# Reordering of the last group's tail on the scalar, vector and tensor engines: probability transposes, context, projection and label stage

A Trainium2 kernel in raw Bass, reviewed for correctness before it was run.

## The reference

~~~python
import numpy as np
import jax
import jax.numpy as jnp
def _softmax(x, axis=-1):
    return jax.nn.softmax(x, axis=axis)
def _gelu(x):
    return jax.nn.gelu(x, approximate=True)
def _silu(x):
    return jax.nn.silu(x)
def _sigmoid(x):
    return jax.nn.sigmoid(x)
def _layernorm(x, axis=-1, eps=1e-05):
    m = jnp.mean(x, axis=axis, keepdims=True)
    v = jnp.var(x, axis=axis, keepdims=True)
    return (x - m) / jnp.sqrt(v + eps)
def _scatter_add(tgt, idx, src, axis=0):
    return tgt.at[idx].add(src)
def _segment_sum(src, seg, n):
    return jax.ops.segment_sum(src, seg, n)
kernel_name = 'mk_adaln_attn_ffn_d1_seqx_r8_f1234f'
def setup_inputs(seed: int=0):
    np.random.seed(seed)
    _w = jnp.asarray
    def _rec_inputs():
        import jax
        import jax.numpy as jnp
        _rk = jax.random.key(seed)
        x = -0.000125 + 0.9999 * jax.random.normal(jax.random.fold_in(_rk, 1), (32, 32, 512), jnp.float32)
        _lenS = 32 - jax.random.randint(jax.random.fold_in(_rk, 7), (32,), 0, max(1, 32 // 4) + 1, jnp.int32)
        _lenS2 = 32 - jax.random.randint(jax.random.fold_in(_rk, 8), (32,), 0, max(1, 32 // 4) + 1, jnp.int32)
        itok_B_0_23 = jax.random.randint(jax.random.fold_in(_rk, 11), (32,), 0, 24, jnp.int32)
        itok_B_0_2 = jax.random.randint(jax.random.fold_in(_rk, 12), (32,), 0, 3, jnp.int32)
        return (x, itok_B_0_23, itok_B_0_2)
    x, itok_B_0_23, itok_B_0_2 = _rec_inputs()
    def _L0_cond_setup():
        import jax, jax.numpy as jnp
        import numpy as np
        R = 16
        ALPHA = 32
        SCALING = ALPHA / R
        SLOTS = 32
        IN_F = 512
        OUT_F = 512
        B, T = (8, 128)
        key = jax.random.key(seed)
        k1, k2, k3, k4, k5, k6 = jax.random.split(key, 6)
        x = jax.random.normal(k1, (B, T, IN_F), dtype=jnp.float32)
        adapter_mapping = jax.random.randint(k2, (B,), 0, SLOTS, dtype=jnp.int32)
        W = jax.random.normal(k3, (OUT_F, IN_F), dtype=jnp.float32) * 0.02
        b = jax.random.normal(k4, (OUT_F,), dtype=jnp.float32) * 0.02
        lora_As = jax.random.normal(k5, (SLOTS, IN_F, R), dtype=jnp.float32) * 0.02
        lora_Bs = jax.random.normal(k6, (SLOTS, R, OUT_F), dtype=jnp.float32) * 0.02
        return {'x': x, 'adapter_mapping': adapter_mapping, 'W': W, 'b': b, 'lora_As': lora_As, 'lora_Bs': lora_Bs}
    _L0_cond_all = _L0_cond_setup()
    _L0_cond_in = {k: v for k, v in _L0_cond_all.items() if k in ('W', 'b', 'lora_As', 'lora_Bs')}
    del _L0_cond_all
    def _L0_attn_setup():
        import jax, jax.numpy as jnp
        import numpy as np
        D_IN = 512
        D_OUT = 512
        HEADS = 32
        KV_GROUPS = 8
        HEAD_DIM = D_OUT // HEADS
        GROUP_SIZE = HEADS // KV_GROUPS
        CONTEXT_LEN = 512
        ROPE_BASE = 10000.0
        BATCH, TOKENS = (1, 256)
        def _rope_tables(context_length, head_dim, theta_base):
            inv_freq = 1.0 / theta_base ** (np.arange(0, head_dim, 2)[:head_dim // 2].astype(np.float32) / head_dim)
            pos = np.arange(context_length, dtype=np.float32)
            angles = pos[:, None] * inv_freq[None, :]
            angles = np.concatenate([angles, angles], axis=1)
            return (jnp.asarray(np.cos(angles), jnp.float32), jnp.asarray(np.sin(angles), jnp.float32))
        def _apply_rope(x, cos, sin):
            hd = x.shape[-1]
            x1, x2 = (x[..., :hd // 2], x[..., hd // 2:])
            rotated = jnp.concatenate([-x2, x1], axis=-1)
            return x * cos + rotated * sin
        key = jax.random.key(seed)
        kx, kq, kk, kv, ko = jax.random.split(key, 5)
        s = 0.02
        x = jax.random.normal(kx, (BATCH, TOKENS, D_IN), jnp.float32)
        Wq = jax.random.normal(kq, (D_IN, D_OUT), jnp.float32) * s
        Wk = jax.random.normal(kk, (D_IN, KV_GROUPS * HEAD_DIM), jnp.float32) * s
        Wv = jax.random.normal(kv, (D_IN, KV_GROUPS * HEAD_DIM), jnp.float32) * s
        Wo = jax.random.normal(ko, (D_OUT, D_OUT), jnp.float32) * s
        cos, sin = _rope_tables(CONTEXT_LEN, HEAD_DIM, ROPE_BASE)
        return {'x': x, 'Wq': Wq, 'Wk': Wk, 'Wv': Wv, 'Wo': Wo, 'cos': cos, 'sin': sin}
    _L0_attn_all = _L0_attn_setup()
    _L0_attn_in = {k: v for k, v in _L0_attn_all.items() if k in ('Wq', 'Wk', 'Wv', 'Wo', 'cos', 'sin')}
    del _L0_attn_all
    def _L0_cond2_setup():
        import jax, jax.numpy as jnp
        import numpy as np
        B, S, D_IN, D_OUT = (4, 256, 512, 512)
        R, NUM_LABELERS = (32, 5)
        LORA_SCALING = 16 / 32
        key = jax.random.key(seed)
        k1, k2, k3, k4, k5 = jax.random.split(key, 5)
        x = jax.random.normal(k1, (B, S, D_IN), dtype=jnp.float32)
        labeler_index = jax.random.randint(k2, (B,), 0, NUM_LABELERS, dtype=jnp.int64)
        W = jax.random.normal(k3, (D_OUT, D_IN), dtype=jnp.float32) * 0.02
        lora_A = jax.random.normal(k4, (NUM_LABELERS, D_IN, R), dtype=jnp.float32) * 0.02
        lora_B_w = jax.random.normal(k5, (D_OUT, R), dtype=jnp.float32) * 0.02
        return {'x': x, 'labeler_index': labeler_index, 'W': W, 'lora_A': lora_A, 'lora_B_w': lora_B_w}
    _L0_cond2_all = _L0_cond2_setup()
    _L0_cond2_in = {k: v for k, v in _L0_cond2_all.items() if k in ('W', 'lora_A', 'lora_B_w')}
    del _L0_cond2_all
    def _L0_ffn_setup():
        import jax, jax.numpy as jnp
        import numpy as np
        LORA_SCALE = 16.0 / jnp.sqrt(16.0)
        TOP_K = 2
        key = jax.random.key(seed)
        k1, k2, k3, k4 = jax.random.split(key, 4)
        B_, S, D, O, E, R = (4, 256, 512, 512, 4, 16)
        x = jax.random.normal(k1, (B_, S, D), dtype=jnp.float32)
        router_w = jax.random.normal(k2, (E, D), dtype=jnp.float32) * 0.02
        A = jax.random.normal(k3, (E, R, D), dtype=jnp.float32) * 0.02
        B = jax.random.normal(k4, (O,), dtype=jnp.float32)
        B = jax.random.normal(k4, (E, O, R), dtype=jnp.float32) * 0.02
        return {'x': x, 'router_w': router_w, 'A': A, 'B': B}
    _L0_ffn_all = _L0_ffn_setup()
    _L0_ffn_in = {k: v for k, v in _L0_ffn_all.items() if k in ('router_w', 'A', 'B')}
    del _L0_ffn_all
    return {'x': x, 'itok_B_0_23': itok_B_0_23, 'itok_B_0_2': itok_B_0_2, 'L0_cond_W': _L0_cond_in['W'], 'L0_cond_b': _L0_cond_in['b'], 'L0_cond_lora_As': _L0_cond_in['lora_As'], 'L0_cond_lora_Bs': _L0_cond_in['lora_Bs'], 'L0_attn_Wq': _L0_attn_in['Wq'], 'L0_attn_Wk': _L0_attn_in['Wk'], 'L0_attn_Wv': _L0_attn_in['Wv'], 'L0_attn_Wo': _L0_attn_in['Wo'], 'L0_attn_cos': _L0_attn_in['cos'], 'L0_attn_sin': _L0_attn_in['sin'], 'L0_cond2_W': _L0_cond2_in['W'], 'L0_cond2_lora_A': _L0_cond2_in['lora_A'], 'L0_cond2_lora_B_w': _L0_cond2_in['lora_B_w'], 'L0_ffn_router_w': _L0_ffn_in['router_w'], 'L0_ffn_A': _L0_ffn_in['A'], 'L0_ffn_B': _L0_ffn_in['B']}
def reference(x, itok_B_0_23, itok_B_0_2, L0_cond_W, L0_cond_b, L0_cond_lora_As, L0_cond_lora_Bs, L0_attn_Wq, L0_attn_Wk, L0_attn_Wv, L0_attn_Wo, L0_attn_cos, L0_attn_sin, L0_cond2_W, L0_cond2_lora_A, L0_cond2_lora_B_w, L0_ffn_router_w, L0_ffn_A, L0_ffn_B):
    import jax
    import jax.numpy as jnp
    def _L0_cond_ref(x, adapter_mapping, W, b, lora_As, lora_Bs):
        import jax, jax.numpy as jnp
        import numpy as np
        R = 16
        ALPHA = 32
        SCALING = ALPHA / R
        SLOTS = 32
        IN_F = 512
        OUT_F = 512
        B, T = (8, 128)
        base_out = jnp.einsum('bti,oi->bto', x, W) + b
        A = lora_As[adapter_mapping]
        Bm = lora_Bs[adapter_mapping]
        lora_h = jnp.einsum('bti,bir->btr', x, A)
        lora_out = jnp.einsum('btr,bro->bto', lora_h, Bm)
        return base_out + lora_out * SCALING
    def _L0_attn_ref(x, Wq, Wk, Wv, Wo, cos, sin):
        import jax, jax.numpy as jnp
        import numpy as np
        D_IN = 512
        D_OUT = 512
        HEADS = 32
        KV_GROUPS = 8
        HEAD_DIM = D_OUT // HEADS
        GROUP_SIZE = HEADS // KV_GROUPS
        CONTEXT_LEN = 512
        ROPE_BASE = 10000.0
        BATCH, TOKENS = (1, 256)
        def _rope_tables(context_length, head_dim, theta_base):
            inv_freq = 1.0 / theta_base ** (np.arange(0, head_dim, 2)[:head_dim // 2].astype(np.float32) / head_dim)
            pos = np.arange(context_length, dtype=np.float32)
            angles = pos[:, None] * inv_freq[None, :]
            angles = np.concatenate([angles, angles], axis=1)
            return (jnp.asarray(np.cos(angles), jnp.float32), jnp.asarray(np.sin(angles), jnp.float32))
        def _apply_rope(x, cos, sin):
            hd = x.shape[-1]
            x1, x2 = (x[..., :hd // 2], x[..., hd // 2:])
            rotated = jnp.concatenate([-x2, x1], axis=-1)
            return x * cos + rotated * sin
        B, T, _ = x.shape
        q = (x @ Wq).reshape(B, T, HEADS, HEAD_DIM).transpose(0, 2, 1, 3)
        k = (x @ Wk).reshape(B, T, KV_GROUPS, HEAD_DIM).transpose(0, 2, 1, 3)
        v = (x @ Wv).reshape(B, T, KV_GROUPS, HEAD_DIM).transpose(0, 2, 1, 3)
        cos_t, sin_t = (cos[:T], sin[:T])
        q = _apply_rope(q, cos_t, sin_t)
        k = _apply_rope(k, cos_t, sin_t)
        qg = q.reshape(B, KV_GROUPS, GROUP_SIZE, T, HEAD_DIM)
        scores = jnp.einsum('bgptd,bgsd->bgpts', qg, k)
        causal = jnp.triu(jnp.ones((T, T), bool), k=1)
        scores = jnp.where(causal, -jnp.inf, scores)
        weights = jax.nn.softmax(scores / jnp.sqrt(jnp.float32(HEAD_DIM)), axis=-1)
        ctx = jnp.einsum('bgpts,bgsd->bgptd', weights, v)
        ctx = ctx.reshape(B, HEADS, T, HEAD_DIM).transpose(0, 2, 1, 3).reshape(B, T, D_OUT)
        return ctx @ Wo
    def _L0_cond2_ref(x, labeler_index, W, lora_A, lora_B_w):
        import jax, jax.numpy as jnp
        import numpy as np
        B, S, D_IN, D_OUT = (4, 256, 512, 512)
        R, NUM_LABELERS = (32, 5)
        LORA_SCALING = 16 / 32
        base = jnp.einsum('bsi,oi->bso', x, W)
        labelers_A = lora_A[labeler_index]
        low = jnp.einsum('bsi,bir->bsr', x, labelers_A)
        delta = jnp.einsum('bsr,or->bso', low, lora_B_w) * LORA_SCALING
        return base + delta
    def _L0_ffn_ref(x, router_w, A, B):
        import jax, jax.numpy as jnp
        import numpy as np
        LORA_SCALE = 16.0 / jnp.sqrt(16.0)
        TOP_K = 2
        D = x.shape[-1]
        flat = x.reshape(-1, D)
        logits = flat @ router_w.T
        topk_vals, topk_idx = jax.lax.top_k(logits, TOP_K)
        sparse = jnp.full_like(logits, -jnp.inf)
        rows = jnp.arange(logits.shape[0])[:, None]
        sparse = sparse.at[rows, topk_idx].set(topk_vals)
        gates = jax.nn.softmax(sparse, axis=-1)
        mid = jnp.einsum('tf,erf->ter', flat, A)
        all_deltas = jnp.einsum('ter,eor->teo', mid, B) * LORA_SCALE
        delta = jnp.einsum('te,teo->to', gates, all_deltas)
        return delta.reshape(*x.shape[:-1], -1)
    x = x + _L0_attn_ref(_L0_cond_ref(x, itok_B_0_23, L0_cond_W, L0_cond_b, L0_cond_lora_As, L0_cond_lora_Bs), L0_attn_Wq, L0_attn_Wk, L0_attn_Wv, L0_attn_Wo, L0_attn_cos, L0_attn_sin)
    x = x + _L0_ffn_ref(_L0_cond2_ref(x, itok_B_0_2, L0_cond2_W, L0_cond2_lora_A, L0_cond2_lora_B_w), L0_ffn_router_w, L0_ffn_A, L0_ffn_B)
    return x
_drawn_inputs = setup_inputs
def setup_inputs(seed=0):
    import zlib
    import numpy as np
    out = dict(_drawn_inputs(seed))
    spreads = {}
    factors = {'L0_cond_b': 8.0,
     'L0_cond_lora_As': 8.0,
     'L0_cond_lora_Bs': 8.0,
     'L0_attn_Wq': 8.0,
     'L0_attn_Wk': 8.0,
     'L0_attn_cos': 8.0,
     'L0_attn_sin': 8.0,
     'L0_cond2_lora_A': 7.624,
     'L0_cond2_lora_B_w': 7.707}
    for name, (base, spread) in spreads.items():
        noise = np.random.default_rng([zlib.crc32(name.encode()), seed]).standard_normal(out[name].shape)
        drawn = base * np.exp(spread * noise) if base else spread * noise
        out[name] = jnp.asarray(drawn.astype(out[name].dtype))
    for name, factor in factors.items():
        out[name] = (out[name] * factor).astype(out[name].dtype)
    return out
~~~

## The kernel before

This version passed the check below.

Parts that the change does not touch are left out, as marked.

~~~python
from contextlib import ExitStack
import numpy as np
import concourse.bass as bass
from concourse import mybir
F32 = mybir.dt.float32
F32R = mybir.dt.float32r
I32 = mybir.dt.int32
ALU = mybir.AluOpType
ACT = mybir.ActivationFunctionType
AX = mybir.AxisListType
P = 128
B, T, D = 32, 32, 512
KT = D // P
G = 4
SEQ = B // G
TOK = SEQ * T
TT = TOK // P
HD, NG, PH = 16, 8, 4
R1, R2 = 16, 32
SLOTS, LABELS = 32, 5
E, R = 4, 16
EW = E * R + E
PAIRS = SEQ // 2
NEG = -3.0e38
STEPS = 9
POOL_SLOTS = 3
C_ID, C_ROT, C_CAUSAL, C_KG, C_SLOT, C_LABEL, C_VG, C_TRI, C_N = 0, 128, 256, 288, 296, 304, 308, 324, 356
# ... lines 28 to 45 left out
def program(nc, x, slot_ids, label_ids, cW, cb, lA, lB, wq, wk, wv, wo, cos, sin, w2, a2, bw, rw, fA, fB, consts, out):
    ctx = ExitStack()
    with ctx:
        def sb(name, shape, dt=F32):
            return ctx.enter_context(nc.sbuf_tensor(name, shape, dt))
        def sem(name):
            return ctx.enter_context(nc.semaphore(name))
        K = sb("K", [P, C_N])
# ... lines 54 to 56 left out
        WT = [sb(f"WT{i}", [P, KT, D], F32R) for i in "hl"]
# ... lines 58 to 67 left out
        RA = sb("RA", [EW, D])
        RAT = sb("RAT", [P, KT, EW])
        RT = sb("RT", [P, KT, EW])
# ... lines 71 to 73 left out
        BT = sb("BT", [E * R, D])
# ... lines 75 to 77 left out
        CS = sb("CS", [P, 2, T])
# ... lines 79 to 99 left out
        PT = sb("PT", [P, 2, 2, 2, P])
# ... lines 101 to 118 left out
        bank = [ctx.enter_context(nc.psum_tensor(f"bank{i}", [P, 512], F32)) for i in range(8)]
        FR, SMALL, SC, PTB, CTX, OUT = bank[0:2], bank[2], bank[3:5], bank[5], bank[6], bank[7]
        TB = [OUT, PTB]
        LB = SC
# ... lines 123 to 217 left out
        def _(act):
# ... lines 219 to 223 left out
            def lay_adapters(g):
# ... lines 225 to 229 left out
                copy(A1[0][:].rearrange("p k s r -> p s k r"), A1n[:]).then_inc(a1_laid, 1)
            def lay_labels(g):
                act.wait_ge(d_a2, 16 * SEQ * (g + 1))
                if not (isinstance(g, int) and g == 0):
                    act.wait_ge(low_ps, TT * g)
                copy(A2[:].rearrange("p k s r -> p s k r"), A2n[:]).then_inc(a2_laid, 1)
            def x_cols(g):
                for h in range(2):
                    act.wait_ge(xT_ps, 2 * g + h + 1)
                    copy(xT[0][:, 2 * h:2 * h + 2].rearrange("p k t -> p (k t)"), FR[h][:]).then_inc(xT_sb, 1)
            def y_cols(g, h):
                act.wait_ge(y_ps, 2 * g + h + 1)
                for c in (2 * h, 2 * h + 1):
                    nc.scalar.activation(yT[:, c, :], FR[h][:, (c % 2) * TOK:(c % 2 + 1) * TOK], ACT.Identity,
                                         bias=bias[:, c:c + 1]).then_inc(y_sb, 1)
            def q_cols(g, h):
                act.wait_ge(q_ps, 2 * g + h + 1)
                copy(qk[:, 2 * h:2 * h + 2].rearrange("p k t -> p (k t)"), FR[h][:]).then_inc(q_sb, 1)
            def kv_cols(g):
                act.wait_ge(kv_ps, g + 1)
                copy(qk[:, PH, :], SMALL[:, 0:TOK]).then_inc(kv_sb, 1)
                copy(v[:].rearrange("p t n -> p (t n)"), SMALL[:, TOK:2 * TOK]).then_inc(kv_sb, 1)
            def exp(g, j):
                act.wait_ge(shifted, PAIRS * g + j + 1)
                nc.scalar.activation(ex[:, j].rearrange("p a b -> p (a b)"), sm[:, j % 2].rearrange("p a b -> p (a b)"),
                                     ACT.Exp, scale=HD ** -0.5).then_inc(exped, 1)
            def pt_copy(g, j, src=PTB):
                act.wait_ge(pt_ps, PAIRS * g + j + 1)
                copy(PT[:, j % 2].rearrange("p a b c -> p (a b c)"), src[:]).then_inc(pt_sb, 1)
            def ctx_copy(g, j, src=CTX):
                act.wait_ge(ctx_ps, PAIRS * g + j + 1)
                copy(cT[0][:, :, 2 * j:2 * j + 2, :].rearrange("p h s t -> p s h t"),
                     src[:, 0:2 * P].rearrange("p (s h t) -> p s h t", s=2, h=PH)).then_inc(ctx_sb, 1)
            def x1_cols(g, t, tb=TB):
                act.wait_ge(x1T_ps, TT * g + t + 1)
                copy(x1T[:, t].rearrange("p k n -> p (k n)"), tb[t][:]).then_inc(x1T_sb, 1)
            def gate_exp(g, t=None):
                n, ts = (0, slice(0, TT)) if t is None else (t, slice(t, t + 1))
                act.wait_ge(g_step, STEPS * (g + n) + 4)
                nc.scalar.activation(le[:, ts].rearrange("p t e -> p (t e)"), lm[:, ts].rearrange("p t e -> p (t e)"),
                                     ACT.Exp).then_inc(g_exp, 1)
            def mgT_copy(g, t=None, tb=TB):
                for t in range(TT) if t is None else (t,):
                    act.wait_ge(mgT_ps, TT * g + t + 1)
                    copy(mgT[:, t], tb[t][0:E * R, 0:P]).then_inc(mgT_sb, 1)
            def both(a, b, first=False):
                lay_adapters(a)
                x_cols(a)
                exp(b, 0)
                exp(b, 1)
                if not first:
                    gate_exp(b - 1)
                y_cols(a, 0)
                if not first:
                    mgT_copy(b - 1)
                y_cols(a, 1)
                pt_copy(b, 0)
                ctx_copy(b, 0)
                pt_copy(b, 1)
                exp(b, 2)
                q_cols(a, 0)
                ctx_copy(b, 1)
                exp(b, 3)
                pt_copy(b, 2)
                lay_labels(b)
                q_cols(a, 1)
                ctx_copy(b, 2)
                pt_copy(b, 3)
                kv_cols(a)
                ctx_copy(b, 3)
                x1_cols(b, 0)
                x1_cols(b, 1)
            act.wait_ge(zeroed, 1)
            nc.scalar.activation(gs[:], mg[:, 0, 0:TT], ACT.Exp)
            act.dma_start(Wqn[:], wq.rearrange("(c p) n -> p c n", p=P)).then_inc(d_q, 16)
            x_cols(0)
            for k in range(KT):
                act.wait_ge(WT_ps, k + 1)
                copy(WT[0][:, k], bank[3 + k][:]).then_inc(WT_h, 1)
            lay_adapters(0)
            act.wait_ge(RAT_ps, 1)
            copy(RAT[:].rearrange("p c n -> p (c n)"), OUT[:, 0:KT * EW]).then_inc(RAT_sb, 1)
            act.wait_ge(d_b, 16)
            y_cols(0, 0)
            y_cols(0, 1)
            act.wait_ge(RT_ps, 1)
            copy(RT[:].rearrange("p c n -> p (c n)"), PTB[:, 0:KT * EW]).then_inc(RT_sb, 1)
            q_cols(0, 0)
            q_cols(0, 1)
            kv_cols(0)
            act.wait_ge(C4_ps, 1)
            copy(C4[:], OUT[:, 0:EW]).then_inc(C4_sb, 1)
            act.wait_ge(BT_ps, 1)
            nc.scalar.mul(BT[:].rearrange("q (p k) -> q k p", k=KT),
                          CTX[0:E * R].rearrange("q (k p) -> q k p", k=KT), 4.0).then_inc(BT_sb, 1)
            act.wait_ge(d_o, 16 * NG)
            for h in range(PH):
                copy(Wo[0][:, h], Won[:, h]).then_inc(Wo_h, 1)
            both(1, 0, first=True)
            with act.Fori(1, G - 1) as g:
                both(g + 1, g)
            b = G - 1
            exp(b, 0)
            exp(b, 1)
            pt_copy(b, 0, FR[0])
            exp(b, 2)
            ctx_copy(b, 0, CTX)
            pt_copy(b, 1, FR[1])
            ctx_copy(b, 1, SMALL)
            exp(b, 3)
            lay_labels(b)
            pt_copy(b, 2, FR[0])
            gate_exp(b - 1)
            ctx_copy(b, 2, CTX)
            pt_copy(b, 3, FR[1])
            ctx_copy(b, 3, SMALL)
            mgT_copy(b - 1)
            x1_cols(b, 0, LB)
            x1_cols(b, 1, LB)
            gate_exp(b, 0)
            mgT_copy(b, 0, LB)
            gate_exp(b, 1)
            mgT_copy(b, 1, LB)
        @block.gpsimd
        def _(pool):
            def adapters_rest(g):
                pool.wait_ge(a1_laid, g + 1)
                if not (isinstance(g, int) and g == 0):
                    pool.wait_ge(h_ps, g)
                nc.gpsimd.tensor_tensor(A1[1][:].rearrange("p k s r -> p s k r"), A1n[:],
                                        A1[0][:].bitcast(F32).rearrange("p k s r -> p s k r"), ALU.subtract).then_inc(A1_l, 1)
            def norm(g, j):
                pool.wait_ge(recip, PAIRS * g + j + 1)
                nc.gpsimd.tensor_tensor(ex[:, j], ex[:, j],
                                        ri[:, j, :, None].broadcast_to((P, 2 * NG, T)), ALU.mult).then_inc(normed, 1)
            def shift(g, j):
                pool.wait_ge(maxed, PAIRS * g + j + 1)
                nc.gpsimd.tensor_tensor(sm[:, j % 2], sm[:, j % 2], mx[:, j, :, None].broadcast_to((P, 2 * NG, T)),
                                        ALU.subtract).then_inc(shifted, 1)
            def times_cos(dst, src, n):
                return nc.gpsimd.tensor_tensor(dst, src, CS[:, 0, None, :].broadcast_to((P, n, T)), ALU.mult)
            def q_times_cos(g, h):
                pool.wait_ge(q_sb, 2 * g + h + 1)
                s = slice(2 * h, 2 * h + 2)
                times_cos(qkc[:, s].rearrange("p h (s t) -> p (h s) t", t=T),
                          qk[:, s].rearrange("p h (s t) -> p (h s) t", t=T), 2 * SEQ).then_inc(q_cos, 1)
            def k_times_cos(g):
                pool.wait_ge(kv_sb, 2 * g + 1)
                times_cos(qkc[:, PH].rearrange("p (s t) -> p s t", t=T),
                          qk[:, PH].rearrange("p (s t) -> p s t", t=T), SEQ).then_inc(k_cos, 1)
            def k_sum(g):
                pool.wait_ge(k_sin, g + 1)
                pool.wait_ge(k_cos, g + 1)
                nc.gpsimd.tensor_tensor(kr[:], qkc[:, PH], qks[:, PH], ALU.add).then_inc(k_rope, 1)
            def q_sum(g, h):
                pool.wait_ge(q_sin, 2 * g + h + 1)
                pool.wait_ge(q_cos, 2 * g + h + 1)
                s = slice(2 * h, 2 * h + 2)
                nc.gpsimd.tensor_tensor(qr[:, :, s, :].rearrange("p s h t -> p h s t"),
                                        qkc[:, s].rearrange("p h (s t) -> p h s t", t=T),
                                        qks[:, s].rearrange("p h (s t) -> p h s t", t=T), ALU.add).then_inc(q_rope, 1)
            def k_blocks(g, j):
                if j == 0:
                    pool.wait_ge(k_rope, g + 1)
                for s in (2 * j, 2 * j + 1):
                    i = nc.gpsimd.tensor_tensor(Kbd[:, s], kr[:, None, T * s:T * (s + 1)].broadcast_to((P, NG, T)),
                                                K[:, C_KG:C_KG + NG, None].broadcast_to((P, NG, T)), ALU.mult)
                i.then_inc(kbd_sb, 1)
            def rope(g):
                k_sum(g)
                k_blocks(g, 0)
                q_sum(g, 0)
                q_sum(g, 1)
                for j in range(1, PAIRS):
                    k_blocks(g, j)
            pool.wait_ge(d_ids, 32)
            load_slots(pool, 0, range(POOL_SLOTS), d_slot_pool)
            adapters_rest(0)
            pool.wait_ge(CS_sb, 1)
            q_times_cos(0, 0)
            k_times_cos(0)
            rope(0)
            with pool.Fori(0, G - 1) as g:
                adapters_rest(g + 1)
                norm(g, 0)
                norm(g, 1)
                norm(g, 2)
                norm(g, 3)
                q_times_cos(g + 1, 0)
                q_times_cos(g + 1, 1)
                k_times_cos(g + 1)
                rope(g + 1)
            b = G - 1
            shift(b, 1)
            norm(b, 0)
            shift(b, 2)
            norm(b, 1)
            shift(b, 3)
            norm(b, 2)
            norm(b, 3)
        @block.vector
        def _(dve):
            V = nc.vector
            def x_rest(g):
                for h in range(2):
                    dve.wait_ge(xT_sb, 2 * g + h + 1)
                    V.tensor_tensor(xT[1][:, 2 * h:2 * h + 2].rearrange("p k t -> p (k t)"), FR[h][:],
                                    xT[0][:, 2 * h:2 * h + 2].bitcast(F32).rearrange("p k t -> p (k t)"),
                                    ALU.subtract).then_inc(xT_l, 1)
            def y_split(g, h):
                for c in (2 * h, 2 * h + 1):
                    dve.wait_ge(y_sb, KT * g + c + 1)
                    V.tensor_copy(yS[0][:, c], yT[:, c]).then_inc(yT_h, 1)
                    dve.wait_ge(yT_h, KT * g + c + 1)
                    V.tensor_tensor(yS[1][:, c], yT[:, c], yS[0][:, c].bitcast(F32), ALU.subtract).then_inc(yT_l, 1)
            def ctx_rest(g, j, src=CTX):
# ... lines 446 to 460 left out
            def shift(g, j):
                mask_max(g, j)
                dve.wait_ge(maxed, PAIRS * g + j + 1)
                V.tensor_tensor(sm[:, j % 2], sm[:, j % 2], mx[:, j, :, None].broadcast_to((P, 2 * NG, T)),
                                ALU.subtract).then_inc(shifted, 1)
            def sums(g, j):
                dve.wait_ge(exped, PAIRS * g + j + 1)
                V.tensor_reduce(su[:, j], ex[:, j], AX.X, ALU.add).then_inc(summed, 1)
# ... lines 469 to 476 left out
            def q_times_sin(g, h):
                dve.wait_ge(rotq_ps, 2 * g + h + 1)
                times_sin(qks[:, 2 * h:2 * h + 2].rearrange("p h (s t) -> p (h s) t", t=T),
                          FR[h][:].rearrange("p (a t) -> p a t", t=T), 2 * SEQ).then_inc(q_sin, 1)
            def v_blocks(g, t):
                dve.wait_ge(vr_ps, TT * g + t + 1)
# ... lines 483 to 515 left out
                after(3)
                step(V.tensor_tensor(above[:, ts], above[:, ts], K[:, None, C_TRI:C_TRI + 2 * E * E].rearrange(
                    "p a (e c j) -> p a e c j", e=E, c=2).broadcast_to((P, nt, E, 2, E)), ALU.mult))
                after(5)
                step(V.tensor_reduce(rk[:, ts], above[:, ts].rearrange("p t e c j -> p t e (c j)"), AX.X, ALU.add))
                after(6)
                dve.wait_ge(g_exp, g + n + 1)
                step(V.scalar_tensor_tensor(out=gw[:, ts], in0=rk[:, ts], scalar=1.5, in1=le[:, ts],
                                            op0=ALU.is_lt, op1=ALU.mult))
                after(7)
                step(V.tensor_reduce(gs[:, ts], gw[:, ts], AX.X, ALU.add))
                after(8)
                step(V.reciprocal(gr[:, ts], gs[:, ts]))
                after(9)
                for t in tiles:
                    V.scalar_tensor_tensor(out=mg[:, t, 0:E * R].rearrange("p (e r) -> p e r", e=E),
                                           in0=mid[:, t, 0:E * R].rearrange("p (e r) -> p e r", e=E), scalar=gr[:, t:t + 1],
                                           in1=gw[:, t, :, None].broadcast_to((P, E, R)), op0=ALU.mult,
                                           op1=ALU.mult).then_inc(g_mid, 1)
            def finish(g, order=(1, 0), tb=TB, dst=None):
                for n, t in enumerate(order):
                    dve.wait_ge(dl_ps, TT * g + n + 1)
                    V.tensor_tensor((dst or x1)[:, t], tb[t][:], (dst or x1)[:, t], ALU.add).then_inc(fin_sb, 1)
            def both(a, b, first=False):
                x_rest(a)
                if first:
                    shift(b, 0)
                shift(b, 1)
                sums(b, 0)
                adapter_mask(a)
                if not first:
                    gates(b - 1)
                y_split(a, 0)
                sums(b, 1)
                if not first:
                    finish(b - 1)
                y_split(a, 1)
                shift(b, 2)
                ctx_rest(b, 0)
                sums(b, 2)
                shift(b, 3)
                ctx_rest(b, 1)
                sums(b, 3)
                if first:
                    for h in range(PH):
                        dve.wait_ge(Wo_h, h + 1)
                        V.tensor_tensor(Wo[1][:, h], Won[:, h], Wo[0][:, h].bitcast(F32), ALU.subtract).then_inc(Wo_l, 1)
                ctx_rest(b, 2)
                ctx_rest(b, 3)
                k_times_sin(a)
                residual(b, 0)
                q_times_sin(a, 0)
                q_times_sin(a, 1)
                residual(b, 1)
                v_blocks(a, 0)
                label_mask(b, 0)
                v_blocks(a, 1)
                label_mask(b, 1)
                shift(a, 0)
            V.memset(mg[:], 0.0).then_inc(zeroed, 1)
            x_rest(0)
            for k in range(KT):
                dve.wait_ge(WT_h, k + 1)
                V.tensor_tensor(WT[1][:, k], bank[3 + k][:], WT[0][:, k].bitcast(F32), ALU.subtract).then_inc(WT_l, 1)
            dve.wait_ge(d_K, 16)
            V.tensor_copy(spread[:], ident.rearrange("p (s t) -> p s t", s=4)[:, :, None, :].broadcast_to((P, 4, 4, T))).then_inc(spread_laid, 1)
            dve.wait_ge(d_q, 16)
            for c in range(KT):
                wide = Wqn[:, c].rearrange("p (g h d) -> p h g d", g=NG, h=PH)
                V.tensor_copy(Wq[0][:, c].rearrange("p h (g d) -> p h g d", g=NG), wide).then_inc(Wq_h, 1)
                dve.wait_ge(Wq_h, c + 1)
                V.tensor_tensor(Wq[1][:, c].rearrange("p h (g d) -> p h g d", g=NG), wide,
                                Wq[0][:, c].bitcast(F32).rearrange("p h (g d) -> p h g d", g=NG), ALU.subtract).then_inc(wq_laid, 1)
            adapter_mask(0)
            dve.wait_ge(d_cs, 32)
            V.tensor_copy(cs8[:], cs[:, :, None, :].broadcast_to((T, 2, NG, HD))).then_inc(cs_laid, 1)
            y_split(0, 0)
            y_split(0, 1)
            dve.wait_ge(CS_ps, 1)
            V.tensor_copy(CS[:].rearrange("p a t -> p (a t)"), bank[3][:, 0:2 * T]).then_inc(CS_sb, 1)
            dve.wait_ge(d_k, 16)
            V.tensor_copy(Wk[0][:], Wkn[:]).then_inc(Wk_h, 1)
            dve.wait_ge(Wk_h, 1)
            V.tensor_tensor(Wk[1][:], Wkn[:], Wk[0][:].bitcast(F32), ALU.subtract).then_inc(Wk_l, 1)
            dve.wait_ge(d_bw, 16)
            V.tensor_copy(Bw4[:], Bw[:, :, None, :].broadcast_to((P, KT, 4, R2))).then_inc(bw_laid, 1)
            dve.wait_ge(d_bf, 16)
            V.tensor_copy(Bk[:], Bf[:].rearrange("p e k r -> p k e r")).then_inc(bf_laid, 1)
            dve.wait_ge(q_sb, 2)
            V.tensor_tensor(qkc[:, 2:4].rearrange("p h (s t) -> p (h s) t", t=T), qk[:, 2:4].rearrange("p h (s t) -> p (h s) t", t=T),
                            CS[:, 0, None, :].broadcast_to((P, 2 * SEQ, T)), ALU.mult).then_inc(q_cos, 1)
            k_times_sin(0)
            q_times_sin(0, 0)
            q_times_sin(0, 1)
            v_blocks(0, 0)
            v_blocks(0, 1)
            both(1, 0, first=True)
            with dve.Fori(1, G - 1) as g:
                both(g + 1, g)
            b = G - 1
            mask_max(b, 1)
            sums(b, 0)
            mask_max(b, 2)
            sums(b, 1)
            mask_max(b, 3)
            ctx_rest(b, 0, CTX)
            sums(b, 2)
            ctx_rest(b, 1, SMALL)
            sums(b, 3)
            gates(b - 1)
            ctx_rest(b, 2, CTX)
            residual(b, 0, LB, xres)
            ctx_rest(b, 3, SMALL)
            finish(b - 1)
            label_mask(b, 0, LB)
            residual(b, 1, LB, xres)
            gates(b, 0, LB)
            label_mask(b, 1, LB)
            gates(b, 1, LB)
            finish(b, (0, 1), LB, xres)
        @block.tensor
        def _(pe):
            def mm(dst, lhsT, rhs, start, stop):
                return nc.tensor.matmul(dst, lhsT, rhs, start=start, stop=stop)
            def mm3(dst, lhsT, rhs, start, stop):
                mm(dst, lhsT[0], rhs[0], start, False)
                mm(dst, lhsT[0], rhs[1], False, False)
                return mm(dst, lhsT[1], rhs[0], False, stop)
            def tr(dst, src, n=P):
                return nc.tensor.transpose(dst, src, ident[0:n, 0:n])
            def x_transposes(g):
                pe.wait_ge(d_x, 16 * (TT * g + TT))
                for h in range(2):
                    for k in (2 * h, 2 * h + 1):
                        for t in range(TT):
                            c = (k % 2) * TOK + t * P
                            i = tr(FR[h][:, c:c + P], xin[:, t, k:D:KT])
                    i.then_inc(xT_ps, 1)
            def adapter_in(g):
                pe.wait_ge(A1_l, g + 1)
                for k in range(KT):
                    i = mm3(SMALL[:, 0:TOK], [w[:, k].rearrange("p s r -> p (s r)") for w in A1],
                            [z[:, k] for z in xT], k == 0, k == KT - 1)
                i.then_inc(h_ps, 1)
            def y_base(g, h):
                for c in (2 * h, 2 * h + 1):
                    dst = FR[h][:, (c % 2) * TOK:(c % 2 + 1) * TOK]
                    for k in range(KT):
                        w, z = [w[:, k, P * c:P * (c + 1)] for w in WT], [z[:, k] for z in xT]
                        for n, (u, r) in enumerate(((0, 0), (0, 1), (1, 0))):
                            if isinstance(g, int) and g == 0 and c == 0 and n == 0:
                                pe.wait_ge(WT_l, k + 1)
                            nc.tensor.matmul(dst, w[u], z[r], start=(c % 2 == 0 and k == 0 and n == 0), stop=False,
                                             skip_group_check=True)
            def y_adapter(g, h):
                if h == 0:
                    pe.wait_ge(h_sb, g + 1)
                for c in (2 * h, 2 * h + 1):
                    dst = FR[h][:, (c % 2) * TOK:(c % 2 + 1) * TOK]
                    i = nc.tensor.matmul(dst, B1[:, P * c:P * (c + 1)], hT[:], start=False, stop=True, skip_group_check=True)
                i.then_inc(y_ps, 1)
            def y_tiles(g, h):
                y_base(g, h)
                y_adapter(g, h)
            def q_tiles(g, h):
                if h == 0:
                    pe.wait_ge(yT_l, KT * (g + 1))
                for q in (2 * h, 2 * h + 1):
                    dst = FR[h][:, (q % 2) * TOK:(q % 2 + 1) * TOK]
                    for c in range(KT):
                        i = mm3(dst, [w[:, c, q] for w in Wq], [z[:, c] for z in yS], c == 0, c == KT - 1)
                i.then_inc(q_ps, 1)
            def kv_tiles(g):
                for c in range(KT):
                    mm3(SMALL[:, 0:TOK], [w[:, c] for w in Wk], [z[:, c] for z in yS], c == 0, c == KT - 1)
                for t in range(TT):
                    for c in range(KT):
                        i = mm(SMALL[:, TOK + P * t:TOK + P * (t + 1)], yT[:, c, P * t:P * (t + 1)], Wv[:, c],
                               c == 0, c == KT - 1)
                i.then_inc(kv_ps, 1)
            def rotate_k(g):
                pe.wait_ge(kv_sb, 2 * g + 2)
                mm(SMALL[:, 0:TOK], rot, qk[:, PH], True, True).then_inc(rotk_ps, 1)
            def rotate_q(g):
                for h in range(2):
                    pe.wait_ge(q_sb, 2 * g + h + 1)
                    mm(FR[h][:], rot, qk[:, 2 * h:2 * h + 2].rearrange("p h t -> p (h t)"), True, True).then_inc(rotq_ps, 1)
            def v_spread(g, t):
                if t == 0:
                    pe.wait_ge(k_sin, g + 1)
                else:
                    pe.wait_ge(vbd_sb, 2 * TT * g + 2)
                for s in range(4):
                    i = mm(SMALL[:, P * s:P * (s + 1)],
                           spread[:, s].rearrange("p a t -> p (a t)"), v[:, t], True, True)
                i.then_inc(vr_ps, 1)
            def scores(g, j):
                if j < 2:
                    pe.wait_ge(q_rope, 2 * g + 2)
                    if not (isinstance(g, int) and g == 0):
                        pe.wait_ge(masked, PAIRS * g - 2 + j + 1)
                else:
                    pe.wait_ge(masked, PAIRS * g + j - 1)
                pe.wait_ge(kbd_sb, PAIRS * g + j + 1)
                for s in range(2):
                    i = mm(SC[j % 2][:, 2 * P * s:2 * P * (s + 1)], qr[:, 2 * j + s].rearrange("p h t -> p (h t)"),
                           Kbd[:, 2 * j + s].rearrange("p g t -> p (g t)"), True, True)
                i.then_inc(sc_ps, 1)
            def p_transposes(g, j, dst=PTB, banks=1):
                pe.wait_ge(normed, PAIRS * g + j + 1)
                if j >= banks:
                    pe.wait_ge(pt_sb, PAIRS * g + j - banks + 1)
# ... lines 728 to 732 left out
            def context(g, j, dst=CTX, banks=1):
# ... lines 734 to 741 left out
                i.then_inc(ctx_ps, 1)
            def project(g, t, tb=TB):
                pe.wait_ge(cT_l, PAIRS * g + 2 * (t + 1))
                if isinstance(g, int) and g == 0 and t == 0:
# ... lines 746 to 750 left out
            def x1_transposes(g, t, tb=TB, src=None):
# ... lines 752 to 754 left out
                i.then_inc(x1T_ps, 1)
            def label_in(g, t, tb=TB):
                pe.wait_ge(x1T_sb, TT * g + t + 1)
                pe.wait_ge(a2_laid, g + 1)
# ... lines 759 to 772 left out
            def both(a, b, first=False):
# ... lines 774 to 779 left out
                    mid_logits(b - 1, 1)
                pe.wait_ge(xT_l, 2 * a + 2)
                if first:
                    y_base(a, 0)
                    adapter_in(a)
                    y_base(a, 1)
                    y_adapter(a, 0)
                else:
                    adapter_in(a)
                    y_tiles(a, 0)
                    y_base(a, 1)
                    mid_transpose(b - 1, 0)
                    mid_transpose(b - 1, 1)
                y_adapter(a, 1)
                if not first:
                    delta(b - 1, 1)
                    delta(b - 1, 0)
                scores(b, 2)
                if not first:
                    pe.wait_ge(fin_sb, TT * (b - 1) + 1)
                p_transposes(b, 0)
                scores(b, 3)
                context(b, 0)
                p_transposes(b, 1)
                q_tiles(a, 0)
                context(b, 1)
                p_transposes(b, 2)
                q_tiles(a, 1)
                context(b, 2)
                p_transposes(b, 3)
                kv_tiles(a)
                context(b, 3)
                rotate_k(a)
                if not first:
                    pe.wait_ge(fin_sb, TT * b)
                project(b, 0)
                rotate_q(a)
                project(b, 1)
                x1_transposes(b, 0)
                v_spread(a, 0)
                x1_transposes(b, 1)
                label_in(b, 0)
                scores(a, 0)
                v_spread(a, 1)
                label_in(b, 1)
                scores(a, 1)
            pe.wait_ge(d_K, 16)
            x_transposes(0)
            for c in range(KT):
                pe.wait_ge(d_W[c], 16)
                for k in range(KT):
                    i = tr(bank[3 + k][:, P * c:P * (c + 1)], Wn[:, c, k:D:KT])
                    if c == KT - 1:
                        i.then_inc(WT_ps, 1)
            pe.wait_ge(xT_l, 2)
            y_base(0, 0)
            y_base(0, 1)
            pe.wait_ge(d_ra, 32)
            for c in range(KT):
                i = tr(OUT[:, EW * c:EW * (c + 1)], RA[:, P * c:P * (c + 1)], EW)
            i.then_inc(RAT_ps, 1)
            adapter_in(0)
            y_adapter(0, 0)
            y_adapter(0, 1)
            pe.wait_ge(cs_laid, 1)
            for a in range(2):
                i = mm(bank[3][:, T * a:T * (a + 1)], cs8[:, a].rearrange("t g d -> t (g d)"), ident[0:T, 0:T], True, True)
            i.then_inc(CS_ps, 1)
            pe.wait_ge(RAT_sb, 1)
            pe.wait_ge(d_w2, 16)
            for k in range(KT):
                for c in range(KT):
                    i = mm(PTB[:, EW * k:EW * (k + 1)], W2[:, c, k:D:KT], RAT[:, c], c == 0, c == KT - 1)
            i.then_inc(RT_ps, 1)
            pe.wait_ge(wq_laid, KT)
            q_tiles(0, 0)
            q_tiles(0, 1)
            pe.wait_ge(Wk_l, 1)
            pe.wait_ge(d_v, 16)
            kv_tiles(0)
            pe.wait_ge(bw_laid, 1)
            for c in range(KT):
                i = mm(OUT[:, 0:EW], Bw4[:, c].rearrange("p a r -> p (a r)"), RAT[:, c], c == 0, c == KT - 1)
            i.then_inc(C4_ps, 1)
            rotate_k(0)
            rotate_q(0)
            pe.wait_ge(spread_laid, 1)
            v_spread(0, 0)
            pe.wait_ge(bf_laid, 1)
            for c in range(KT):
                i = tr(CTX[0:E * R, P * c:P * (c + 1)], Bk[:, c].rearrange("p e r -> p (e r)"))
            i.then_inc(BT_ps, 1)
            v_spread(0, 1)
            pe.wait_ge(RT_sb, 1)
            pe.wait_ge(C4_sb, 1)
            pe.wait_ge(BT_sb, 1)
            both(1, 0, first=True)
            with pe.Fori(1, G - 1) as g:
                both(g + 1, g)
            b = G - 1
            mid_logits(b - 1, 0)
            mid_logits(b - 1, 1)
            scores(b, 2)
            scores(b, 3)
            p_transposes(b, 0, FR[0], 2)
            context(b, 0, CTX, 2)
            p_transposes(b, 1, FR[1], 2)
            context(b, 1, SMALL, 2)
            p_transposes(b, 2, FR[0], 2)
            project(b, 0, LB)
            context(b, 2, CTX, 2)
            p_transposes(b, 3, FR[1], 2)
            context(b, 3, SMALL, 2)
            mid_transpose(b - 1, 0)
            mid_transpose(b - 1, 1)
            x1_transposes(b, 0, LB, xres)
            delta(b - 1, 1)
            delta(b - 1, 0)
            label_in(b, 0, LB)
            project(b, 1, LB)
            mid_logits(b, 0, LB)
            x1_transposes(b, 1, LB, xres)
            label_in(b, 1, LB)
            mid_transpose(b, 0, LB)
            mid_logits(b, 1, LB)
            delta(b, 0, 1, LB)
            mid_transpose(b, 1, LB)
            delta(b, 1, TT, LB)
_INS = ["x", "itok_B_0_23", "itok_B_0_2", "L0_cond_W", "L0_cond_b", "L0_cond_lora_As", "L0_cond_lora_Bs",
        "L0_attn_Wq", "L0_attn_Wk", "L0_attn_Wv", "L0_attn_Wo", "L0_attn_cos", "L0_attn_sin",
        "L0_cond2_W", "L0_cond2_lora_A", "L0_cond2_lora_B_w", "L0_ffn_router_w", "L0_ffn_A", "L0_ffn_B"]
def kernel(**inputs):
    import concourse.bacc as bacc
    from concourse.bass_utils import run_bass_kernel_spmd
    nc = bacc.Bacc("TRN2", target_bir_lowering=False, num_devices=1)
    arrays, args = {}, []
    for name in _INS:
        a = np.ascontiguousarray(inputs[name])
        arrays[name] = a
        args.append(nc.dram_tensor(name, a.shape, mybir.dt.from_np(a.dtype), kind="ExternalInput").ap())
    arrays["constants"] = shape_constants()
    args.append(nc.dram_tensor("constants", (P, C_N), F32, kind="ExternalInput").ap())
    args.append(nc.dram_tensor("out", (B, T, D), F32, kind="ExternalOutput").ap())
    program(nc, *args)
    r = run_bass_kernel_spmd(nc, [arrays], core_ids=[0])
    return r.results[0]["out"]
~~~

## The change

The last group has no following group to overlap with, so its attention tail is latency bound. The change issues the second probability transpose, its copy and the last exponential earlier, so that softmax work for pairs 2 and 3 is not held behind the context copies. On the tensor engine the projections move to places where their inputs should already be ready, and `label_in(b, 0, LB)` goes ahead of `delta(b - 1, 0)`. The vector engine takes `sums(b, 2)` before the first context remainder to match.

~~~diff
--- before.py
+++ after.py
@@ -332,13 +332,12 @@
             exp(b, 0)
             exp(b, 1)
             pt_copy(b, 0, FR[0])
             exp(b, 2)
+            pt_copy(b, 1, FR[1])
+            exp(b, 3)
             ctx_copy(b, 0, CTX)
-            pt_copy(b, 1, FR[1])
             ctx_copy(b, 1, SMALL)
-            exp(b, 3)
-            lay_labels(b)
             pt_copy(b, 2, FR[0])
             gate_exp(b - 1)
             ctx_copy(b, 2, CTX)
             pt_copy(b, 3, FR[1])
@@ -617,10 +616,10 @@
             sums(b, 0)
             mask_max(b, 2)
             sums(b, 1)
             mask_max(b, 3)
+            sums(b, 2)
             ctx_rest(b, 0, CTX)
-            sums(b, 2)
             ctx_rest(b, 1, SMALL)
             sums(b, 3)
             gates(b - 1)
             ctx_rest(b, 2, CTX)
@@ -881,23 +880,23 @@
             mid_logits(b - 1, 1)
             scores(b, 2)
             scores(b, 3)
             p_transposes(b, 0, FR[0], 2)
+            p_transposes(b, 1, FR[1], 2)
             context(b, 0, CTX, 2)
-            p_transposes(b, 1, FR[1], 2)
             context(b, 1, SMALL, 2)
             p_transposes(b, 2, FR[0], 2)
-            project(b, 0, LB)
             context(b, 2, CTX, 2)
             p_transposes(b, 3, FR[1], 2)
+            project(b, 0, LB)
             context(b, 3, SMALL, 2)
             mid_transpose(b - 1, 0)
             mid_transpose(b - 1, 1)
             x1_transposes(b, 0, LB, xres)
             delta(b - 1, 1)
+            project(b, 1, LB)
+            label_in(b, 0, LB)
             delta(b - 1, 0)
-            label_in(b, 0, LB)
-            project(b, 1, LB)
             mid_logits(b, 0, LB)
             x1_transposes(b, 1, LB, xres)
             label_in(b, 1, LB)
             mid_transpose(b, 0, LB)
~~~

## The check

The check is the build for the chip, then a run in the instruction-level simulator with its race detector on. The run must end, and the outputs must be finite and agree with the reference within bounds. The ways it can end:

A. it passes
B. a data race: two accesses to the same memory (SBUF, PSUM or DRAM) that nothing orders, a PSUM bank conflict among them
C. a semaphore race: a wait that different increments can meet, or an increment or clear that is not ordered with a wait and can change what the wait sees
D. deadlock or hang: instructions wait on each other for ever, whether the build finds the cycle, the simulator stops, or the run times out
E. NaN or inf turns up in an output or on the way
F. wrong values: finite, but they differ from the reference by more than the check allows
G. a read of memory that was never written or still holds another tile's data, or an access out of bounds
H. the build refuses the kernel: no space, an operand or instruction that the hardware rules do not allow, or a check of the builder such as low-precision accumulation
I. the chip stops the program with an error

## The review, before the run

The steady-state `both` bodies are untouched. Only the tail with `b = G - 1 = 3` changes, so each semaphore is checked at g = 3.

**a2_laid (least trust).** The only visible producer is `lay_labels`, whose copy ends in `.then_inc(a2_laid, 1)`. The consumer is `label_in`: `pe.wait_ge(a2_laid, g + 1)`.
- Before the change, `both(1, 0, first=True)` ran `lay_labels(0)`. `act.Fori(1, G - 1)` ran it for g = 1 and 2, and the tail ran `lay_labels(b)`. That is 4 increments, and `label_in(3, 0, LB)` needs 4.
- The scalar hunk removes three lines (`pt_copy(b, 1, FR[1])`, `exp(b, 3)`, `lay_labels(b)`) and adds two (`pt_copy(b, 1, FR[1])`, `exp(b, 3)`). The header `-332,13 +332,12` agrees with a net loss of one line.
- No other hunk adds `lay_labels` on any engine, so the total is now 3.

**What follows from 3 < 4.**
- PE passes `delta(b - 1, 1)` and `project(b, 1, LB)`, then stops at `label_in(b, 0, LB)`.
- `delta(b - 1, 0)`, now behind it, is never issued. DVE's `finish(b - 1)` gets dl_ps = 5 for its first step and waits for 6 for ever.
- ACT completes `x1_cols(b, 0, LB)`. It then waits in `x1_cols(b, 1, LB)` for x1T_ps = 8, while PE has given 7.
- Pool has ended, and nothing left can raise a2_laid. The stale A2 is not read, because the wait stands in front of the matmuls, so this is a hang and not wrong values.

**Other reorderings, checked for cycles.**
- `p_transposes(b, 1)` before `context(b, 0)` needs normed 14. Pool reaches `norm(b, 1)` after `shift(b, 2)`, and its sum comes from `sums(b, 1)`. None of these needs context 0. Safe.
- `exp(b, 3)` before `ctx_copy(b, 0)` needs shifted 16. Pool's `shift(b, 3)` follows `norm(b, 1)`, and DVE's `mask_max(b, 3)` precedes every `ctx_rest`. Safe.
- `sums(b, 2)` before `ctx_rest(b, 0)` needs exped 15, from `exp(b, 2)`, which stands before the context copies on ACT. Safe.
- `p_transposes(b, 3)` before `project(b, 0)` needs normed 16, through `sums(b, 3)`. That sum follows `ctx_rest(b, 1)` and does not need the projection. Safe.
- `project(b, 1, LB)` needs cT_l = 12 + 4 = 16, from `ctx_rest(b, 3)`. DVE runs that before `finish(b - 1)`, so moving `delta(b - 1, 0)` later makes no cycle by itself.

**Buffers and banks.**
- PT[0] is rewritten by `pt_copy(b, 2)` after pt_ps from `p_transposes(b, 2)`, which PE issues after `context(b, 0)`. PT[1] is protected in the same way by `context(b, 1)`. Safe.
- FR[1] at the earlier `p_transposes(b, 1)`: its last reader, `q_times_sin`, is ordered through q_sin, q_rope, scores and normed. The rewrite at pair 3 waits for pt_sb 14. Safe.
- LB is SC. `mask_max(b, 2)` and `mask_max(b, 3)` precede all the `ctx_rest` calls on DVE, so cT_l orders the score reads before both projections. `project(b, 1)` uses LB[1] while `label_in(b, 0)` uses LB[0], so the swap does not collide.
- CTX and SMALL still alternate. Their order on ACT, DVE and PE is kept for each pair.

**Numerics, shapes, build.** No operand, dtype or access pattern changes, and nothing new is allocated.

The one possible escape is an increment of a2_laid in omitted lines. The old count matches the wait exactly, which makes that unlikely.

Chances: A 2%, B 2%, C 1%, D 93%, E 0.5%, F 0.5%, G 0.5%, H 0.5%, I 0%.

Forecast: D.

## The result

The version deadlocked.

~~~text
DeadlockException: Deadlock detected!
simulate(): machine quiescent with 47 timeline(s) still parked — deadlock:
  core 0 I-1141: parked on SemWait { wait: SyncWait { sync_type: semaphore, id: 188, ant_name: Some("x1T_ps"), wait_mode: sem_ge_imm, wait_value: Some(8), wait_reg: None }, receive_overhead_ns: 8 }
  core 0 I-1143: parked on DeviceAcquire { device: Engine { engine: Activation, component: WAIT_STAGE }, role: OTHER, parts: DeviceParts { mask: 65535, mode: 0 } }
  core 0 I-1145: parked on DeviceAcquire { device: Engine { engine: Activation, component: WAIT_STAGE }, role: OTHER, parts: DeviceParts { mask: 65535, mode: 0 } }
  core 0 I-1147: parked on DeviceAcquire { device: Engine { engine: Activation, component: WAIT_STAGE }, role: OTHER, parts: DeviceParts { mask: 65535, mode: 0 } }
  core 0 I-1149: parked on DeviceAcquire { device: Engine { engine: Activation, component: WAIT_STAGE }, role: OTHER, parts: DeviceParts { mask: 65535, mode: 0 } }
  core 0 I-1738: parked on SemWait { wait: SyncWait { sync_type: semaphore, id: 199, ant_name: Some("dl_ps"), wait_mode: sem_ge_imm, wait_value: Some(6), wait_reg: None }, receive_overhead_ns: 7 }
  core 0 I-1740: parked on DeviceAcquire { device: Engine { engine: DVE, component: WAIT_STAGE }, role: OTHER, parts: DeviceParts { mask: 65535, mode: 0 } }
  core 0 I-1742: parked on DeviceAcquire { device: Engine { engine: DVE, component: WAIT_STAGE }, role: OTHER, parts: DeviceParts { mask: 65535, mode: 0 } }
  core 0 I-2759: parked on DeviceAcquire { device: Engine { engine: PE, component: WAIT_STAGE }, role: OTHER, parts: DeviceParts { mask: 65535, mode: 0 } }
  core 0 I-2759: parked on SemWait { wait: SyncWait { sync_type: semaphore, id: 152, ant_name: Some("a2_laid"), wait_mode: sem_ge_imm, wait_value: Some(4), wait_reg: None }, receive_overhead_ns: 29 }
  core 0 I-2760: parked on DeviceAcquire { device: Engine { engine: PE, component: WAIT_STAGE }, role: OTHER, parts: DeviceParts { mask: 65535, mode: 0 } }
  core 0 I-2761: parked on DeviceAcquire { device: Engine { engine: PE, component: WAIT_STAGE }, role: OTHER, parts: DeviceParts { mask: 65535, mode: 0 } }
  core 0 I-2762: parked on DeviceAcquire { device: Engine { engine: PE, component: WAIT_STAGE }, role: OTHER, parts: DeviceParts { mask: 65535, mode: 0 } }
  core 0 I-2764: parked on DeviceAcquire { device: Engine { engine: PE, component: WAIT_STAGE }, role: OTHER, parts: DeviceParts { mask: 65535, mode: 0 } }
  core 0 I-2766: parked on DeviceAcquire { device: Engine { engine: PE, component: WAIT_STAGE }, role: OTHER, parts: DeviceParts { mask: 65535, mode: 0 } }
[cut]
~~~

## The repair

A later version passed the same check. Against the failing version:

~~~diff
--- before.py
+++ after.py
@@ -323,18 +323,19 @@
             nc.scalar.mul(BT[:].rearrange("q (p k) -> q k p", k=KT),
                           CTX[0:E * R].rearrange("q (k p) -> q k p", k=KT), 4.0).then_inc(BT_sb, 1)
             act.wait_ge(d_o, 16 * NG)
             for h in range(PH):
                 copy(Wo[0][:, h], Won[:, h]).then_inc(Wo_h, 1)
             both(1, 0, first=True)
             with act.Fori(1, G - 1) as g:
                 both(g + 1, g)
             b = G - 1
+            lay_labels(b)
             exp(b, 0)
             exp(b, 1)
             pt_copy(b, 0, FR[0])
             exp(b, 2)
             pt_copy(b, 1, FR[1])
             exp(b, 3)
             ctx_copy(b, 0, CTX)
             ctx_copy(b, 1, SMALL)
             pt_copy(b, 2, FR[0])
~~~

## Why

**The fault.** The scalar-engine hunk drops `lay_labels(b)` from the last group's tail. It takes out `exp(b, 3)` and `lay_labels(b)` together and puts back only `exp(b, 3)`, higher up. In the printed code `lay_labels` holds the only increment of `a2_laid`: `copy(A2[:].rearrange("p k s r -> p s k r"), A2n[:]).then_inc(a2_laid, 1)`.

**The count, with `G = 4`.**
- `both(1, 0, first=True)` calls `lay_labels(0)`.
- `act.Fori(1, G - 1)` calls it for groups 1 and 2. That makes 3.
- The consumer is `pe.wait_ge(a2_laid, g + 1)` in `label_in`. For group 3 it needs 4, the value the tool prints for I-2759.

**How the other parked waits arise.**
- PE's tail order is `x1_transposes(b, 0, LB, xres)`, `delta(b - 1, 1)`, `project(b, 1, LB)`, `label_in(b, 0, LB)`, `delta(b - 1, 0)`, `mid_logits(b, 0, LB)`, `x1_transposes(b, 1, LB, xres)`. PE stops at the fourth, so the last three are never carried out.
- ACT runs `x1_cols(b, 0, LB)`, then `x1_cols(b, 1, LB)`, which waits for x1T_ps = 2·3 + 1 + 1 = 8 (I-1141). The increment belongs to `x1_transposes(b, 1, LB, xres)`, behind PE's stopped instruction.
- DVE runs `finish(b - 1)`, which waits for dl_ps = 5 and then 6 (I-1738). The sixth belongs to `delta(b - 1, 0)`, also behind the stopped instruction.

This is a missing increment and not a cycle. ACT and DVE wait for PE. PE waits for an increment that no remaining printed instruction makes: after `x1_cols(b, 1, LB)` ACT has only `gate_exp` and `mgT_copy` calls. The printed entries parked on `WAIT_STAGE` belong to the same three engines; one is I-2759 itself, and the others fit instructions queued behind the blocked ones. The report is cut, so the rest of its 47 entries are not seen.

Moving `delta(b - 1, 0)` behind `label_in(b, 0, LB)` is why dl_ps appears in the message. In the old PE order both deltas came first. That move shapes the message and does not cause the stop.

**The repair.** Its one line, `lay_labels(b)` at the head of ACT's tail, brings the count to 4. It also lays group 3's data into A2, so it cures the fault. Dropping or lowering the wait in `label_in` would instead let the matmuls start with no group 3 layout behind them (not run).

The new position keeps the guard on reuse of A2. `lay_labels(3)` waits for d_a2 = 16·8·4 = 512 and for low_ps = 2·3 = 6. PE's second `label_in` for group 2 stands in the last loop trip's `both`, before PE's tail. The `x1_cols` calls it needs precede ACT's tail. The passing run confirms that ACT does not wait there for ever.

All the other reorderings remain in the repaired version, which passed. None of them breaks the check.

**Not settled.** The message gives the wanted value 4, not the value reached; 3 comes from counting the code. The lines that raise dl_ps and low_ps are left out, as is the DMA side of d_a2. Whether `lay_labels(b)` would also serve at its old place after `exp(b, 3)` under the new order was not run.

## On a chip

Very likely yes: the missing increment is part of the program, so PE would wait for a2_laid = 4 on a chip too and the execution would end in a timeout (not run on a chip). This rests on the count in the code and on the Trainium skill's page "Debugging Trainium Hangs", which names unsatisfiable semaphore waits as a usual cause of kernel hangs.

## The review in hindsight

The review was right in letter and mechanism. The deciding step was to treat the scalar hunk as a balance of calls: "removes three lines (`pt_copy(b, 1, FR[1])`, `exp(b, 3)`, `lay_labels(b)`) and adds two". It checked this against the header `-332,13 +332,12` and then found no other hunk that puts `lay_labels` back.

It turned the loss into 3 increments against a wait for 4. It followed PE's order past the stop and predicted both secondary waits, x1T_ps for 8 and dl_ps for 6, as the tool printed them.

It also closed the other reorderings that it listed with a count or an order in code. The repaired version keeps all of those moves and passed, which bears that out. No real flaw shows.

## What to carry to other kernels

When a change claims only to reorder calls, pair every removed line with an added one. For any call left over, list the semaphores it raises and recount increments against waits over prologue, loop trips and tail. A peeled last iteration needs its own count, since here the loop body was untouched and still one increment was short. In a deadlock report, look for the parked wait whose missing increment lies in no instruction still to come: the waits on the other engines may only be behind it.
